# A change to a kernel

A Trainium2 kernel in raw Bass. Each change is traced through the code before it is run; then its result is given, and at the end why.

## The inputs

From the reference program:

~~~python
kernel_name = 'mk_gnn_ffn_d1_gnn_r8_6375b1'
~~~

The reference program's inputs, by name, type and shape:

~~~text
x: float32 [1250, 512]
src: int32 [21250]
dst: int32 [21250]
edge_weight: float32 [21250]
L0_gnn_alpha: float32 [1]
L0_gnn_beta: float32 [1]
L0_gnn_sigma: float32 [1]
L0_ffn_W_ih: float32 [4, 2048, 512]
L0_ffn_W_hh: float32 [4, 2048, 512]
L0_ffn_b_ih: float32 [4, 2048]
L0_ffn_b_hh: float32 [4, 2048]
L0_ffn_W_sel: float32 [4, 1536]
L0_ffn_b_sel: float32 [4]
~~~

## The kernel

This version passes the check below. Parts that the changes do not touch are left out, as marked.

~~~python
import concourse.bass as bass
from concourse import mybir
from contextlib import ExitStack
def gnn_then_selected_lstm(
    nc: bass.Bass,
    x: bass.AP,
    src_main: bass.AP,
    src_tail: bass.AP,
    dst_main: bass.AP,
    dst_tail: bass.AP,
    ew_main: bass.AP,
    ew_tail: bass.AP,
    scalars: bass.AP,
    w_ih: bass.AP,
    w_hh: bass.AP,
    b_ih: bass.AP,
    b_hh: bass.AP,
    w_sel_state: bass.AP,
    w_sel_x: bass.AP,
    out: bass.AP,
):
    f32, f16, i32, u32 = mybir.dt.float32, mybir.dt.float16, mybir.dt.int32, mybir.dt.uint32
    ALU, ACT, AX = mybir.AluOpType, mybir.ActivationFunctionType, mybir.AxisListType
    P = 128
    N, D = x.shape
    RT = -(-N // P)
    NP = RT * P
    LAST = N - (RT - 1) * P
    KC = D // P
    S = w_sel_x.shape[2]
    G = 4
    SUB = D // P
    EC = src_main.shape[1]
    ET = src_tail.shape[0]
    NQ = 4
    ECP = -(-(EC + 1) // NQ) * NQ
    NN = NP * NP
    CW = NN // P + 1
    ITERS = 10
    COLS = [(c, min(512, NP - c)) for c in range(0, NP, 512)]
    TB = 64
    BLOCKS = -(-N // TB)
    UNITS = S * 4 * 4
    SG = S * G
    AHEAD = (BLOCKS - 1) * TB
    EPS = 1e-5
    A, B = 11, 13
    MS, OS = 15, 11
    GATE_SCALE = float(2 ** (A + B + 1))
    PIECES = ((0, 2 * P, 0), (2 * P, P, 3 * P), (3 * P, P, 2 * P))
    WB = 4
    WIT = S * KC * 2 // WB
    adj = [nc.dram_tensor(f"adjacency_{b}", (P * CW,), f32, kind="Internal").ap() for b in range(2)]
    pick_dram = nc.dram_tensor("guessed_sets", (NP,), i32, kind="Internal").ap()
    x1_dram = nc.dram_tensor("x1_rows", (NP, D), f32, kind="Internal").ap()
    ctx = ExitStack()
    with ctx:
        def sb(name, shape, dt, where=ctx):
            return where.enter_context(nc.sbuf_tensor(name, shape, dt))
        def sem(name):
            return ctx.enter_context(nc.semaphore(name))
        ident = sb("ident", [P, P], f32)
        ones = sb("ones", [P, P], f32)
        xT = sb("xT", [P, KC, NP], f32)
# ... lines 65 to 83 left out
        with ExitStack() as graph:
            X = sb("X", [P, RT, D], f32, graph)
            O0 = sb("O0", [P, RT, D], f32, graph)
            O1 = sb("O1", [P, RT, D], f32, graph)
            Adj = sb("Adj", [P, RT, NP], f32, graph)
            Adj1 = sb("Adj1", [P, CW], f32, graph)
            sim = sb("sim", [P, 2, NP], f32, graph)
            not_ident = sb("not_ident", [P, P], f32, graph)
            below = sb("below", [P, P], f32, graph)
# ... lines 93 to 96 left out
            ew = sb("ew", [P, ECP], f32, graph)
# ... lines 98 to 101 left out
            kdiag = sb("kdiag", [P, NQ, P], f32, graph)
            same = sb("same", [P, NQ, P], f32, graph)
            junk = sb("junk", [P, NQ, P], f32, graph)
            earlier = sb("earlier", [P, NQ], f32, graph)
            shift = sb("shift", [P, NQ], f32, graph)
            total = sb("total", [P, NQ, 1], f32, graph)
# ... lines 108 to 113 left out
        O_parts = [o[:, :, :].bitcast(f16).rearrange("p t (a d) -> p a t d", a=2) for o in (O0, O1)]
        adj_words = Adj[:, :, :].rearrange("p t n -> p (t n)")
        XB = adj_words[:, 0:RT * D].rearrange("p (t d) -> p t d", t=RT)
        T = adj_words[:, RT * D:2 * RT * D].rearrange("p (t d) -> p t d", t=RT)
        inv_b = sim[:, 0, :]
        WH = sb("WH", [P, S * KC, 2, 4, D], f16)
        gxb = sb("gxb", [P, 2 * TB, UNITS], f32)
        wst = gxb[:, TB:2 * TB, :].rearrange("p t c -> p (t c)").rearrange("p (b j n) -> p b j n", b=WB, j=2)
        wring = sb("wring", [P, SUB, KC, P], f32)
        wcur = sb("wcur", [P, KC, P], f32)
        xcur = sb("xcur", [P, KC, TB], f32)
        ubias = sb("ubias", [P, UNITS], f32)
        gx_now = sb("gx_now", [P, G * SUB], f32)
# ... lines 127 to 133 left out
        tanc = sb("tanc", [P, SUB], f32)
        hfull = sb("hfull", [P, SUB], f32)
        hparts = sb("hparts", [P, SUB, 2], f16)
        lx_now = sb("lx_now", [P, S], f32)
        owsel = sb("owsel", [P, SUB, S], f32)
        wselT = sb("wselT", [P, 2 * SUB, S], f32)
        lmax = sb("lmax", [1, 1], f32)
        lmark = sb("lmark", [1, S], f32)
        pick = sb("pick", [1, 1], i32)
        hist = xT
        pick_row = sb("pick_row", [1, NP], i32)
        x1_t = wring[:, 0:2, :, :].rearrange("p b k n -> p b (k n)")
        out_t = wring[:, 2:4, :, :].rearrange("p b k n -> p b (k n)")
        ps = ctx.enter_context(nc.psum_tensor("ps", [P, 8, 512], f32))
        gate_ps = ps[:, 0, 0:3 * P]
        ogate_ps = ps[:, 4, 0:P]
        logit_ps = ps[0:1, 1, 0:S]
        unit_ps = ps[:, 3, 0:TB]
        x_in = sem("x_in")
        square_ready = sem("square_ready")
        root_ready = sem("root_ready")
        edges_in = sem("edges_in")
        adj_zeroed = sem("adj_zeroed")
        places_free = [sem(f"places_free{b}") for b in range(NQ)]
        small_in = sem("small_in")
        zero_set = sem("zero_set")
        consts = sem("consts")
        masks = sem("masks")
        v = sem("v")
        a = sem("a")
        scal_mm = sem("scal_mm")
        ab_ready = sem("ab_ready")
        xn_ready = sem("xn_ready")
        trans_mm = sem("trans_mm")
        trans_out = sem("trans_out")
        edge_ready = sem("edge_ready")
        kd_ready = [sem(f"kd_ready{b}") for b in range(NQ)]
        kr_ready = [sem(f"kr_ready{b}") for b in range(NQ)]
        same_ready = [sem(f"same_ready{b}") for b in range(NQ)]
        earlier_ready = [sem(f"earlier_ready{b}") for b in range(NQ)]
        shift_ready = [sem(f"shift_ready{b}") for b in range(NQ)]
        total_mm = [sem(f"total_mm{b}") for b in range(NQ)]
        edge_out = [sem(f"edge_out{b}") for b in range(NQ)]
        places_ready = [sem(f"places_ready{b}") for b in range(NQ)]
        prop_ready = sem("prop_ready")
        scattered = [sem(f"scattered{b}") for b in range(2)]
        adj_in = sem("adj_in")
        adj_sum = sem("adj_sum")
        sim_mm = sem("sim_mm")
        sim_masked = sem("sim_masked")
        sim_exp = sem("sim_exp")
        adj_ready = sem("adj_ready")
        deg_mm = sem("deg_mm")
        prop_mm = sem("prop_mm")
        m_ready = sem("m_ready")
        m_high = sem("m_high")
        m_low = sem("m_low")
        t_ready = sem("t_ready")
        t_high = sem("t_high")
        t_low = sem("t_low")
        x1_ready = sem("x1_ready")
        x1_out = sem("x1_out")
        y_ready = sem("y_ready")
        lx_mm = sem("lx_mm")
        lx_ready = sem("lx_ready")
        lx_out = sem("lx_out")
        graph_free = sem("graph_free")
        proj_mm = sem("proj_mm")
        proj_out = sem("proj_out")
# ... lines 203 to 241 left out
        out_mm = sem("out_mm")
        out_sum = sem("out_sum")
        out_done = [sem(f"out_done{b}") for b in range(2)]
        EIT = ECP // NQ
        NCH = len(COLS)
        TQ = [(q, min(4, RT - q)) for q in range(0, RT, 4)]
        NTQ = KC * len(TQ)
        block = ctx.enter_context(nc.Block())
        @block.sync
        def _(sp):
            sp.wait_ge(zero_set, 1)
            sp.dma_start(X[:, 0:RT - 1, :], x[0:(RT - 1) * P, :].rearrange("(t p) d -> p t d", p=P)).then_inc(x_in, 16)
            sp.dma_start(X[0:LAST, RT - 1, :], x[(RT - 1) * P:N, :]).then_inc(x_in, 16)
            sp.wait_ge(zero_set, 2)
            for b in range(2):
                sp.dma_start(adj[b].rearrange("(p n) -> p n", p=P), Adj1[:, :]).then_inc(adj_zeroed, 16)
            for b in range(2):
                sp.wait_ge(scattered[b], 16 * EIT * (NQ // 2))
            sp.dma_start(Adj[:, :, :], adj[0][0:NN].rearrange("(t p n) -> p t n", p=P, n=NP)).then_inc(adj_in, 16)
            sp.dma_start(Adj1[:, 0:RT * NP].rearrange("p (t n) -> p t n", t=RT),
                         adj[1][0:NN].rearrange("(t p n) -> p t n", p=P, n=NP)).then_inc(adj_in, 16)
            sp.wait_ge(x1_ready, 1)
            sp.dma_start(x1_dram.rearrange("(t p) d -> p t d", p=P), X[:, :, :]).then_inc(x1_out, 16)
            sp.wait_ge(lx_ready, 1)
            sp.dma_start(pick_dram.rearrange("(t p) -> p t", p=P), pick_t[:, :], allow_slow_non_contiguous=True).then_inc(lx_out, 16)
            sp.wait_ge(x1_out, 16)
            sp.wait_ge(graph_free, 1)
            w_units = w_ih.rearrange("p s g (k u n) -> p s g k u n", k=KC, u=SUB)
            order = [0, 1, 3, 2]
            def load_unit(q, g, u):
                sp.dma_start(wring[:, u, :, :], w_units[:, bass.ds(q % S, 1), order[g], :, u, :].rearrange("p a k n -> p (a k) n")
                             ).then_inc(wring_in[u], 16)
            with sp.Fori(0, S) as q:
                for g in range(G):
                    for u in range(SUB):
                        sp.wait_ge(wring_free, sp.snap(q * (G * SUB) + (g * SUB + u + 1)))
                        load_unit(q, g, u)
            sp.wait_ge(lx_out, 16)
            sp.dma_start(pick_row[0:1, :], pick_dram.rearrange("(a t) -> a t", a=1)).then_inc(rows_in, 16)
            sp.wait_ge(wring_free, UNITS + SUB)
            for g in range(G):
                for u in range(SUB):
                    if g > 0:
                        sp.wait_ge(wcur_set, (g - 1) * SUB + u + 1)
                    load_unit(sp.snap(0), g, u)
            with sp.Fori(1, (BLOCKS - 1) * S) as q:
                for g in range(G):
                    for u in range(SUB):
                        sp.wait_ge(wcur_set, sp.snap(q * (G * SUB) + ((g - 1) * SUB + u + 1)))
                        load_unit(q, g, u)
            sp.wait_ge(wcur_set, AHEAD)
            for u in range(SUB):
                sp.wait_ge(wring_in[u], 16 * BLOCKS * SG)
            for t in range(RT):
                b = t % 2
                if t >= 2:
                    sp.wait_ge(out_sum, SUB * (t - 1))
                sp.dma_start(x1_t[:, b, :], x1_dram[t * P:(t + 1) * P, :]).then_inc(x1_back[b], 16)
            for b in range(2):
                sp.wait_ge(out_done[b], 16 * (RT // 2))
        @block.gpsimd
        def _(pool):
# ... lines 304 to 309 left out
            pool.affine_select(out=ident[:, :], in_=ident[:, :], compare_op=ALU.not_equal, fill=1.0, base=0,
                               pattern=[[-1, P]], channel_multiplier=1).then_inc(masks, 1)
            pool.iota(dump_i[:, :], pattern=[[0, 1]], base=NN, channel_multiplier=1).then_inc(masks, 1)
            last_word = pool.alloc_register("last_word")
            pool.reg_mov(last_word, P * CW - 1)
# ... lines 315 to 317 left out
            def scatter(q, n):
                pool.wait_ge(places_ready[q], n)
                pool.wait_ge(edge_out[q], n)
                pool.sem_inc(scatter_seen, 1)
                pool.indirect_dma_start(
                    out=adj[q % 2].rearrange("(n a) -> n a", a=1),
                    out_offset=bass.IndirectOffsetOnAxis(ap=where_[:, q, :], axis=0),
                    in_=total[:, q, :], in_offset=None, compute_op=ALU.add,
                    bounds_check=last_word, oob_is_err=True).then_inc(scattered[q % 2], 16)
            def landed(q, n16):
                pool.wait_ge(scattered[q % 2], n16)
                pool.sem_inc(places_free[q], 1)
# ... lines 330 to 350 left out
            for r in range(RT):
                pool.wait_ge(m_high, r + 1)
                pool.tensor_tensor(M_parts[:, 1, r, :], Adj[:, r, :], M_parts[:, 0, r, :], ALU.subtract).then_inc(m_low, 1)
            def low_part(new, r, n):
                pool.wait_ge(t_high, n)
                pool.tensor_tensor(new[:, 1, r, :], T[:, r, :], new[:, 0, r, :], ALU.subtract).then_inc(t_low, 1)
# ... lines 357 to 378 left out
            def logits_of(t):
                pool.tensor_tensor(lx_now[:, :], lx_t[:, bass.ds(t // P, 1), :].rearrange("p t s -> p (t s)"),
                                   ident[:, bass.ds(t % P, 1)].broadcast_to([P, S]), ALU.mult).then_inc(lx_set, 1)
            logits_of(pool.snap(0))
            def keep_state(t, n):
                pool.wait_ge(h_full, n)
                pool.tensor_copy(hist[:, :, bass.ds(t, 1)].rearrange("p s t -> p (s t)"), hfull[:, :]).then_inc(hist_free, 1)
            def next_logits(t, n):
                pool.wait_ge(logits_mm, n)
                logits_of(pool.snap(t + 1))
# ... lines 389 to 406 left out
        def _(act):
            chain = [0]
            def link(ins):
                chain[0] += 1
                ins.then_inc(a, 1)
                act.wait_ge(a, chain[0])
# ... lines 413 to 417 left out
            act.wait_ge(edge_ready, 1)
            for tile, main, tail in ((src_i, src_main, src_tail), (dst_i, dst_main, dst_tail), (ew, ew_main, ew_tail)):
                act.dma_start(tile[:, 0:EC], main).then_inc(edges_in, 16)
                act.dma_start(tile[0:ET, EC:EC + 1], tail).then_inc(edges_in, 16)
            act.wait_ge(scal_mm, 2)
            act.activation(ab[:, 0:2], scal_b[:, 0:2], ACT.Exp).then_inc(ab_ready, 1)
            act.activation(ab[:, 2:3], scal_b[:, 2:3], ACT.Exp, scale=-2.0).then_inc(ab_ready, 1)
            def take_root(n):
                act.wait_ge(square_ready, n)
                act.activation(root[:, :], square[:, :], ACT.Sqrt).then_inc(root_ready, 1)
            take_root(1)
            take_root(2)
            def evacuate_transposes(first):
                for k in range(KC):
                    for q, (r0, m) in enumerate(TQ):
                        i = first + k * len(TQ) + q
                        act.wait_ge(trans_mm, i + 1)
                        act.activation(xT[:, k, r0 * P:(r0 + m) * P], ps[:, i % 8, 0:m * P], ACT.Copy).then_inc(trans_out, 1)
            evacuate_transposes(0)
            act.wait_ge(ab_ready, 3)
            for r in range(RT):
                for c, (c0, m) in enumerate(COLS):
                    act.wait_ge(sim_mm, NCH * r + c + 1)
                    if c0 <= r * P < c0 + m:
                        act.wait_ge(sim_masked, r + 1)
                    if r >= 2:
                        act.wait_ge(adj_ready, r - 1)
                    act.activation(sim[:, r % 2, c0:c0 + m], ps[:, 2 + 3 * (r % 2) + c, 0:m], ACT.Exp,
                                   scale=ab[:, 3:4]).then_inc(sim_exp, 1)
            for r in range(RT):
                act.wait_ge(m_ready, r + 1)
                act.activation(M_parts[:, 0, r, :], Adj[:, r, :], ACT.Copy).then_inc(m_high, 1)
            def high_part(new, r, n):
                act.wait_ge(t_ready, n)
                act.activation(new[:, 0, r, :], T[:, r, :], ACT.Copy).then_inc(t_high, 1)
            for r in range(RT):
                high_part(O_parts[1], r, r + 1)
            with act.Fori(0, ITERS // 2) as i:
                for half in range(2):
                    for r in range(RT):
                        high_part(O_parts[half], r, act.snap(i * (2 * RT) + (RT + half * RT + r + 1)))
            take_root(3)
            evacuate_transposes(NTQ)
            act.wait_ge(x1_out, 16)
            act.wait_ge(graph_free, 1)
            w_v = w_hh.rearrange("p (c b n) -> p c b n", c=S * KC, b=2)
            def load_half(i, b):
                act.wait_ge(whh_low[b], act.snap(i + 1))
                act.dma_start(wst[:, b, :, :].rearrange("p j n -> p (j n)"),
                              w_v[:, bass.ds(i * (WB // 2) + b // 2, 1), b % 2, :].rearrange("p a n -> p (a n)")).then_inc(whh_in[b], 16)
            def split_halves(i, more):
                for b in range(WB):
# ... lines 470 to 474 left out
                    act.wait_ge(whh_in[b], act.snap(i * 16 + 16))
                    chunk = bass.ds(i * (WB // 2) + b // 2, 1)
                    act.activation(wst[:, b, :, 0:3 * P], wst[:, b, :, 0:3 * P], ACT.Copy, scale=float(2 ** (A - 1))).then_inc(whh_scaled[b], 1)
                    act.activation(wst[:, b, :, 3 * P:D], wst[:, b, :, 3 * P:D], ACT.Copy, scale=float(2 ** A)).then_inc(whh_scaled[b], 1)
# ... lines 479 to 503 left out
            with act.Fori(0, BLOCKS - 1) as b:
                with act.Fori(0, TB) as i:
                    n = gates_of(act.snap(b * TB + i))
                    act.wait_ge(unit_mm, n)
                    act.activation(gxb[:, bass.ds(((b + 1) % 2) * TB, TB), bass.ds(i, 1)].rearrange("p t c -> p (t c)"), unit_ps, ACT.Identity,
                                   scale=gscale[:, bass.ds(i, 1)], bias=ubias[:, bass.ds(i, 1)]).then_inc(unit_out, 1)
                act.wait_ge(unit_out, act.snap(b * TB + (TB + 1)))
                act.sem_inc(block_seen, 1)
            with act.Fori(AHEAD, N) as t:
                gates_of(t)
            for t in range(RT):
                b = t % 2
                rows = P if t < RT - 1 else LAST
                act.wait_ge(out_sum, SUB * (t + 1))
                act.dma_start(out[t * P:t * P + rows, :], out_t[0:rows, b, :]).then_inc(out_done[b], 16)
        @block.vector
        def _(dve):
            chain = [0]
            def link(ins):
                chain[0] += 1
                ins.then_inc(v, 1)
                dve.wait_ge(v, chain[0])
            dve.memset(X[:, RT - 1, :], 0.0).then_inc(zero_set, 1)
            dve.memset(Adj1[:, :], 0.0).then_inc(zero_set, 1)
            dve.memset(ones[:, :], 1.0).then_inc(consts, 1)
            dve.memset(ident[:, :], 0.0).then_inc(consts, 1)
            dve.memset(src_i[:, :], 0)
            dve.memset(dst_i[:, :], 0)
            dve.memset(ew[:, :], 0.0).then_inc(edge_ready, 1)
            for s in range(S):
                link(dve.memset(ramp[:, s:s + 1], float(S - s)))
            dve.wait_ge(scal_mm, 1)
            dve.tensor_copy(scal_b[:, :], ps[:, 7, 0:3 + S]).then_inc(scal_mm, 1)
            dve.wait_ge(ab_ready, 2)
            dve.tensor_scalar(ab[:, 3:4], ab[:, 2:3], 0.25, None, ALU.mult).then_inc(ab_ready, 1)
            roots = [0]
            def inverse_root(to):
                roots[0] += 1
                dve.sem_inc(square_ready, 1)
                dve.wait_ge(root_ready, roots[0])
                link(dve.reciprocal(to[:, :], root[:, :]))
                link(dve.tensor_tensor(newton[:, :], to[:, :], to[:, :], ALU.mult))
                link(dve.tensor_tensor(newton[:, :], newton[:, :], square[:, :], ALU.mult))
                link(dve.tensor_scalar(newton[:, :], newton[:, :], -0.5, 1.5, ALU.mult, ALU.add))
                link(dve.tensor_tensor(to[:, :], to[:, :], newton[:, :], ALU.mult))
            def layernorm_stats():
                for r in range(RT):
                    dve.bn_stats(stats[:, r, :], X[:, r, :]).then_inc(v, 1)
                    chain[0] += 1
                dve.wait_ge(v, chain[0])
                for r in range(RT):
                    dve.bn_aggr(mv[:, r, :], stats[:, r, :]).then_inc(v, 1)
                    chain[0] += 1
                dve.wait_ge(v, chain[0])
                link(dve.tensor_scalar(square[:, :], mv[:, :, 1], EPS, None, ALU.add))
                inverse_root(rstd)
            dve.wait_ge(x_in, 32)
            layernorm_stats()
            for r in range(RT):
                link(dve.tensor_scalar(O0[:, r, :], X[:, r, :], mv[:, r, 0:1], rstd[:, r:r + 1], ALU.subtract, ALU.mult))
                link(dve.scalar_tensor_tensor(out=O1[:, r, :], in0=O0[:, r, :], scalar=1.0, in1=O0[:, r, :],
                                              op0=ALU.mult, op1=ALU.mult, accum_out=sumsq[:, r:r + 1]))
            link(dve.tensor_scalar(square[:, :], sumsq[:, :], 1e-12, None, ALU.max))
            inverse_root(sumsq)
            for r in range(RT):
                dve.tensor_scalar(O1[:, r, :], O0[:, r, :], sumsq[:, r:r + 1], None, ALU.mult).then_inc(xn_ready, 1)
            dve.wait_ge(masks, 4)
            link(dve.tensor_copy(dump_f[:, :], dump_i[:, :]))
            dve.wait_ge(edges_in, 16 * 6)
            link(dve.tensor_copy(src_f[:, :], src_i[:, :]))
            link(dve.tensor_copy(dst_f[:, :], dst_i[:, :]))
            for c in range(EC, ECP):
                link(dve.tensor_copy(key[:, c:c + 1], dump_f[:, :]))
            link(dve.scalar_tensor_tensor(out=key[:, 0:EC], in0=dst_f[:, 0:EC], scalar=float(NP), in1=src_f[:, 0:EC],
                                          op0=ALU.mult, op1=ALU.add))
            link(dve.scalar_tensor_tensor(out=key[0:ET, EC:EC + 1], in0=dst_f[0:ET, EC:EC + 1], scalar=float(NP),
                                          in1=src_f[0:ET, EC:EC + 1], op0=ALU.mult, op1=ALU.add))
            link(dve.tensor_scalar(to_dump[:, :], key[:, :], dump_f[:, 0:1], -1.0, ALU.subtract, ALU.mult))
            with dve.Fori(0, EIT) as i:
                n = dve.snap(i + 1)
                kcol = [key[:, bass.ds(i * NQ + b, 1)] for b in range(NQ)]
                dcol = [to_dump[:, bass.ds(i * NQ + b, 1)] for b in range(NQ)]
                for b in range(NQ):
                    dve.tensor_scalar(kdiag[:, b, :], ident[:, :], kcol[b], None, ALU.mult).then_inc(kd_ready[b], 1)
                for b in range(NQ):
                    dve.wait_ge(kr_ready[b], n)
                    dve.tensor_scalar(same[:, b, :], ps[:, 2 * b, 0:P], kcol[b], None, ALU.is_equal).then_inc(same_ready[b], 1)
                    dve.scalar_tensor_tensor(out=junk[:, b, :], in0=ps[:, 2 * b, 0:P], scalar=kcol[b], in1=below[:, :],
                                             op0=ALU.is_equal, op1=ALU.mult, accum_out=earlier[:, b:b + 1]).then_inc(earlier_ready[b], 1)
                for b in range(NQ):
                    dve.wait_ge(earlier_ready[b], n)
                    dve.scalar_tensor_tensor(out=shift[:, b:b + 1], in0=earlier[:, b:b + 1], scalar=1.0, in1=dcol[b],
                                             op0=ALU.min, op1=ALU.mult).then_inc(shift_ready[b], 1)
                for b in range(NQ):
                    dve.wait_ge(shift_ready[b], n)
                    dve.wait_ge(places_free[b], n)
                    dve.tensor_tensor(where_[:, b, :], shift[:, b:b + 1], kcol[b], ALU.add).then_inc(places_ready[b], 1)
                    dve.wait_ge(total_mm[b], n)
                    dve.tensor_copy(total[:, b, :], ps[:, 2 * b + 1, 0:1]).then_inc(edge_out[b], 1)
            dve.wait_ge(adj_in, 32)
            for r in range(RT):
                dve.tensor_tensor(Adj[:, r, :], Adj[:, r, :], Adj1[:, r * NP:(r + 1) * NP], ALU.add).then_inc(adj_sum, 1)
            for r in range(RT):
                c = r // 4
                q = r * P - COLS[c][0]
                dve.wait_ge(sim_mm, NCH * r + c + 1)
                blk = ps[:, 2 + 3 * (r % 2) + c, q:q + P]
                dve.tensor_tensor(blk, blk, not_ident[:, :], ALU.mult).then_inc(sim_masked, 1)
                dve.wait_ge(adj_sum, r + 1)
                dve.wait_ge(sim_exp, NCH * (r + 1))
                dve.tensor_tensor(Adj[:, r, :], Adj[:, r, :], sim[:, r % 2, :], ALU.mult).then_inc(adj_ready, 1)
            dve.wait_ge(deg_mm, 1)
            for c, (c0, m) in enumerate(COLS):
                link(dve.tensor_scalar(inv_b[:, c0:c0 + m], ps[:, c, 0:m], ab[:, 0:1], ab[:, 1:2], ALU.mult, ALU.add))
            link(dve.tensor_scalar(inv_b, inv_b, ab[:, 0:1], None, ALU.add))
            link(dve.reciprocal(inv_b, inv_b))
            for r in range(RT):
                link(dve.scalar_tensor_tensor(out=junk[:, 0, :], in0=inv_b[:, r * P:(r + 1) * P], scalar=1.0, in1=ident[:, :],
                                              op0=ALU.mult, op1=ALU.mult, accum_out=den[:, r:r + 1]))
            link(dve.tensor_scalar(adn[:, :], den[:, :], ab[:, 0:1], float(2 ** MS), ALU.mult, ALU.mult))
            link(dve.tensor_scalar(bdn[:, :], den[:, :], ab[:, 1:2], float(2 ** OS), ALU.mult, ALU.mult))
            link(dve.tensor_scalar(inv_b, inv_b, ab[:, 0:1], float(2 ** MS), ALU.mult, ALU.mult))
            for r in range(RT):
                link(dve.tensor_tensor(Adj[:, r, :], Adj[:, r, :], inv_b, ALU.mult))
                blk = Adj[:, r, r * P:(r + 1) * P]
                dve.scalar_tensor_tensor(out=blk, in0=ident[:, :], scalar=adn[:, r:r + 1], in1=blk,
                                         op0=ALU.mult, op1=ALU.add).then_inc(m_ready, 1)
            dve.wait_ge(m_low, RT)
            for r in range(RT):
                dve.tensor_scalar(T[:, r, :], O0[:, r, :], float(2 ** OS), None, ALU.mult).then_inc(t_ready, 1)
            for r in range(RT):
                link(dve.tensor_scalar(XB[:, r, :], O0[:, r, :], bdn[:, r:r + 1], None, ALU.mult))
            dve.sem_inc(prop_ready, 1)
            with dve.Fori(0, ITERS // 2) as i:
                for half in range(2):
                    for r in range(RT):
                        dve.wait_ge(prop_mm, dve.snap(i * (2 * RT) + (half * RT + r + 1)))
                        dve.scalar_tensor_tensor(out=T[:, r, :], in0=ps[:, r % 8, :], scalar=float(2.0 ** -MS), in1=XB[:, r, :],
                                                 op0=ALU.mult, op1=ALU.add).then_inc(t_ready, 1)
            dve.wait_ge(t_ready, (ITERS + 1) * RT)
            for r in range(RT):
                link(dve.scalar_tensor_tensor(out=X[:, r, :], in0=T[:, r, :], scalar=float(2.0 ** -OS), in1=X[:, r, :],
                                              op0=ALU.mult, op1=ALU.add))
            dve.sem_inc(x1_ready, 1)
            layernorm_stats()
# ... lines 649 to 678 left out
            with dve.Fori(0, SG) as q:
                for u in range(SUB):
                    unit = dve.snap(q * SUB + u)
                    dve.wait_ge(proj_mm, dve.snap(q * SUB + (u + 1)))
                    dve.tensor_scalar(gxb[:, 0:TB, bass.ds(unit, 1)].rearrange("p t c -> p (t c)"), ps[:, 4 + u, 0:TB],
                                      gscale[:, bass.ds(unit, 1)], ubias[:, bass.ds(unit, 1)], ALU.mult, ALU.add).then_inc(proj_out, 1)
            for b in range(WB):
                dve.wait_ge(whh_low[b], WIT + 1)
# ... lines 687 to 701 left out
            def choose(n):
                dve.wait_ge(logits_mm, n)
                dve.tensor_reduce(lmax[:, :], logit_ps, AX.X, ALU.max).then_inc(lmax_ready, 1)
                dve.wait_ge(lmax_ready, n)
                dve.scalar_tensor_tensor(out=lmark[:, :], in0=logit_ps, scalar=lmax[:, 0:1], in1=ramp[0:1, :],
                                         op0=ALU.is_ge, op1=ALU.mult).then_inc(lmark_ready, 1)
                dve.wait_ge(lmark_ready, n)
                dve.tensor_reduce(pick[:, :], lmark[:, :], AX.X, ALU.max).then_inc(pick_ready, 1)
            def cell(m):
                dve.wait_ge(guess_mm, m)
                dve.wait_ge(settled, m)
                dve.tensor_reduce(hsum[:, :], gate_ps.rearrange("p (c q) -> p c q", q=32), AX.X, ALU.add,
                                  apply_transpose=True).then_inc(turned, 1)
                dve.wait_ge(turned, m)
                dve.wait_ge(gx_set, m)
                dve.tensor_tensor(gates[:, :], hsum[:, :], gx_now[:, 0:3 * SUB], ALU.add).then_inc(gates_ready, 1)
                dve.wait_ge(ogate_mm, m)
                dve.tensor_reduce(osum[:, 0, :], ogate_ps.rearrange("p (c q) -> p c q", q=32), AX.X, ALU.add,
                                  apply_transpose=True).then_inc(oturned, 1)
                dve.wait_ge(oturned, m)
                dve.tensor_tensor(osum[:, 1, :], osum[:, 0, :], gx_now[:, 3 * SUB:4 * SUB], ALU.add).then_inc(osum_ready, 1)
                dve.wait_ge(acts_ready, m)
                dve.scalar_tensor_tensor(out=cprod[:, :], in0=acts[:, 0:2 * SUB], scalar=1.0, in1=acts[:, 2 * SUB:4 * SUB],
                                         op0=ALU.add, op1=ALU.mult).then_inc(cprod_ready, 1)
                dve.wait_ge(cprod_ready, m)
                dve.scalar_tensor_tensor(out=acts[:, 3 * SUB:4 * SUB], in0=cprod[:, SUB:2 * SUB], scalar=0.5, in1=cprod[:, 0:SUB],
                                         op0=ALU.mult, op1=ALU.add).then_inc(c_ready, 1)
                dve.wait_ge(otan_ready, m)
                dve.tensor_scalar(osig[:, :], otan[:, :], 1.0, float(2 ** B), ALU.add, ALU.mult).then_inc(osig_ready, 1)
                dve.wait_ge(hist_free, m)
                dve.scalar_tensor_tensor(out=owsel[:, :, :], in0=otan[:, :].rearrange("p (c a) -> p c a", a=1).broadcast_to([P, SUB, S]),
                                         scalar=1.0, in1=wselT[:, SUB:2 * SUB, :], op0=ALU.add, op1=ALU.mult).then_inc(owsel_ready, 1)
                dve.wait_ge(tanc_ready, m)
                dve.wait_ge(osig_ready, m)
# ... lines 736 to 740 left out
            def step(t):
                m = dve.snap(t + 2)
                cell(m)
                choose(m)
# ... lines 745 to 747 left out
            for t in range(RT):
                b = t % 2
                rows = P if t < RT - 1 else LAST
                if t >= 2:
                    dve.wait_ge(out_done[b], 16 * (t // 2))
                dve.wait_ge(x1_back[b], 16 * (t // 2 + 1))
                dve.wait_ge(out_mm, t + 1)
                x1_v = x1_t[0:rows, b, :].rearrange("p (j s q) -> p s j q", j=4, s=SUB)
                out_v = out_t[0:rows, b, :].rearrange("p (j s q) -> p s j q", j=4, s=SUB)
                for s in range(SUB):
                    dve.scalar_tensor_tensor(out=out_v[:, s, :, :],
                                             in0=ps[0:rows, 2 + b, s * P:(s + 1) * P].rearrange("p (j q) -> p j q", j=4),
                                             scalar=float(2.0 ** -(B + 1)), in1=x1_v[:, s, :, :],
                                             op0=ALU.mult, op1=ALU.add).then_inc(out_sum, 1)
        @block.tensor
        def _(pe):
            pe.wait_ge(consts, 1)
            pe.wait_ge(small_in, 16 * 5)
            nc.tensor.matmul(ps[:, 7, 0:3 + S], ones[0:1, :], scal[0:1, :], start=True, stop=True).then_inc(scal_mm, 1)
            pe.wait_ge(masks, 4)
            pe.wait_ge(scal_mm, 2)
            def transposes(src, first, ready, want):
                for k in range(KC):
                    for q, (r0, m) in enumerate(TQ):
                        i = first + k * len(TQ) + q
                        if i >= 8:
                            pe.wait_ge(trans_out, i - 7)
                        for r in range(r0, r0 + m):
                            if k == 0:
                                pe.wait_ge(ready, r + 1)
                            last = nc.tensor.transpose(ps[:, i % 8, (r - r0) * P:(r - r0 + 1) * P],
                                                       src[:, r, k * P:(k + 1) * P], ident[:, :])
                        last.then_inc(trans_mm, 1)
            transposes(O1, 0, xn_ready, 0)
            pe.wait_ge(trans_out, NTQ)
            with pe.Fori(0, EIT) as i:
                n = pe.snap(i + 1)
                for b in range(NQ):
                    pe.wait_ge(kd_ready[b], n)
                    nc.tensor.matmul(ps[:, 2 * b, 0:P], ones[:, :], kdiag[:, b, :], start=True, stop=True).then_inc(kr_ready[b], 1)
                for b in range(NQ):
                    pe.wait_ge(same_ready[b], n)
                    nc.tensor.matmul(ps[:, 2 * b + 1, 0:1], same[:, b, :], ew[:, bass.ds(i * NQ + b, 1)],
                                     start=True, stop=True).then_inc(total_mm[b], 1)
            for q in range(NQ):
                pe.wait_ge(edge_out[q], EIT)
            for r in range(RT):
                for c, (c0, m) in enumerate(COLS):
                    if r >= 2:
                        pe.wait_ge(sim_exp, NCH * (r - 2) + c + 1)
                    for k in range(KC):
                        last = nc.tensor.matmul(ps[:, 2 + 3 * (r % 2) + c, 0:m], xT[:, k, r * P:(r + 1) * P],
                                                xT[:, k, c0:c0 + m], start=(k == 0), stop=(k == KC - 1))
                    last.then_inc(sim_mm, 1)
            pe.wait_ge(adj_ready, RT)
            for c, (c0, m) in enumerate(COLS):
                for r in range(RT):
                    last = nc.tensor.matmul(ps[:, c, 0:m], ones[:, :], Adj[:, r, c0:c0 + m], start=(r == 0), stop=(r == RT - 1))
            last.then_inc(deg_mm, 1)
            pe.wait_ge(prop_ready, 1)
            with pe.Fori(0, ITERS // 2) as i:
                for half in range(2):
                    old = O_parts[1 - half]
                    for r in range(RT):
                        pe.wait_ge(t_ready, pe.snap(i * (2 * RT) + (half * RT + r + RT - (1 if r < RT - 8 else 7))))
                        for c in range(RT):
                            if r == 0:
                                pe.wait_ge(t_low, pe.snap(i * (2 * RT) + (half * RT + c + 1)))
                            for m_part, o_part in ((0, 0), (0, 1), (1, 0)):
                                last = nc.tensor.matmul(ps[:, r % 8, :], M_parts[:, m_part, c, r * P:(r + 1) * P], old[:, o_part, c, :],
                                                        start=(c == 0 and m_part + o_part == 0), stop=(c == RT - 1 and m_part == 1))
                        last.then_inc(prop_mm, 1)
            transposes(O1, NTQ, y_ready, 0)
            pe.wait_ge(trans_out, 2 * NTQ)
            pe.sem_inc(graph_free, 1)
            for t in range(RT):
                for k in range(KC):
                    last = nc.tensor.matmul(ps[:, 0, t * S:(t + 1) * S], xT[:, k, t * P:(t + 1) * P], wselx[:, k, :],
                                            start=(k == 0), stop=(k == KC - 1))
            last.then_inc(lx_mm, 1)
            pe.wait_ge(lx_ready, 1)
            with pe.Fori(0, SG) as q:
                for u in range(SUB):
                    pe.wait_ge(wring_in[u], pe.snap(q * 16 + 16))
                    pe.sem_inc(pieces_seen, 1)
                    pe.wait_ge(proj_out, pe.snap(q * SUB + (u + 1)))
                    for k in range(KC):
                        last = nc.tensor.matmul(ps[:, 4 + u, 0:TB], wring[:, u, k, :], xT[:, k, 0:TB], start=(k == 0), stop=(k == KC - 1))
                    last.then_inc(proj_mm, 1)
                    pe.wait_ge(proj_mm, pe.snap(q * SUB + (u + 1)))
                    pe.sem_inc(wring_free, 1)
            for b in range(WB):
                pe.wait_ge(whh_low[b], WIT + 1)
            def logits(n):
                pe.wait_ge(lx_set, n)
                nc.tensor.matmul(logit_ps, ones[:, 0:1], lx_now[:, :], start=True, stop=False)
                pe.wait_ge(c_ready, n)
                for k in range(SUB):
                    nc.tensor.matmul(logit_ps, acts[:, 3 * SUB + k:3 * SUB + k + 1], wselT[:, k, :], start=False, stop=False)
                pe.wait_ge(tanc_ready, n)
                pe.wait_ge(owsel_ready, n)
                for k in range(SUB):
                    last = nc.tensor.matmul(logit_ps, tanc[:, k:k + 1], owsel[:, k, :], start=False, stop=(k == SUB - 1))
                last.then_inc(logits_mm, 1)
            def cell_products(s, done):
                for k in range(KC):
                    for part in range(2):
                        for j in range(4):
                            last = nc.tensor.matmul(gate_ps[32 * j:32 * j + 2, :], hparts[:, k, :], WH[:, s * KC + k, part, j, 0:3 * P],
                                                    start=(k == 0 and part == 0), stop=(k == KC - 1 and part == 1),
                                                    tile_position=(0, 32 * j))
                last.then_inc(done, 1)
            def output_products(s):
                for k in range(KC):
                    for part in range(2):
                        for j in range(4):
                            last = nc.tensor.matmul(ogate_ps[32 * j:32 * j + 2, :], hparts[:, k, :], WH[:, s * KC + k, part, j, 3 * P:4 * P],
                                                    start=(k == 0 and part == 0), stop=(k == KC - 1 and part == 1),
                                                    tile_position=(0, 32 * j))
                last.then_inc(ogate_mm, 1)
            def of_set(value, work):
                with pe.If_lt(value, 3):
                    with pe.If_lt(value, 2):
                        work(3)
                    with pe.Else():
                        work(2)
                with pe.Else():
                    with pe.If_lt(value, 4):
                        work(1)
                    with pe.Else():
                        work(0)
# ... lines 879 to 886 left out
                def guessed(s):
                    logits(n)
                    pe.wait_ge(h_ready, n)
                    cell_products(s, guess_mm)
                    pe.reg_load(guess_next, pick_row[0:1, bass.ds(t + 1, 1)])
                    pe.wait_ge(pick_ready, n)
                    pe.sem_inc(pick_seen, 1)
                    pe.reg_load(chosen, pick[0:1, 0:1])
                    with pe.If_eq(chosen, S - s):
                        pe.sem_inc(settled, 1)
                        output_products(s)
                def repeated(s):
                    cell_products(s, settled)
                    output_products(s)
# ... lines 901 to 903 left out
            with pe.Fori(0, AHEAD) as t:
# ... lines 905 to 907 left out
                for k in range(KC):
                    last = nc.tensor.matmul(unit_ps, wcur[:, k, :], xcur[:, k, :], start=(k == 0), stop=(k == KC - 1))
                last.then_inc(unit_mm, 1)
            with pe.Fori(AHEAD, N) as t:
                step(t, pe.snap(t + 1))
            pe.wait_ge(hist_free, N + 2)
            for t in range(RT):
# ... lines 915 to 917 left out
                for s in range(SUB):
                    last = nc.tensor.transpose(ps[0:rows, 2 + t % 2, s * P:(s + 1) * P], hist[:, s, t * P:t * P + rows], ident[:, :])
                last.then_inc(out_mm, 1)
def kernel(**inputs):
    import numpy as np
# ... lines 923 to 926 left out
    P, D, S = 128, get["x"].shape[1], get["L0_ffn_W_ih"].shape[0]
# ... lines 928 to 930 left out
    def cut(a):
        return a[:main].reshape(P, main // P), a[main:].reshape(edges - main, 1)
    def by_unit(a):
        a = a.reshape(S, 4, 4, 4, 32)[::-1, order]
        return a.transpose(2, 4, 0, 1, 3).reshape(P, S * 16)
# ... lines 936 to 958 left out
    for name, a in arrays.items():
        a = np.ascontiguousarray(a)
        given[f"in_{name}"] = a
        args.append(nc.dram_tensor(f"in_{name}", a.shape, mb.dt.from_np(a.dtype), kind="ExternalInput").ap())
    out = nc.dram_tensor("out_rows", get["x"].shape, mb.dt.from_np(get["x"].dtype), kind="ExternalOutput").ap()
# ... lines 964 to 967 left out
~~~

## The check

Each version is built for the chip and then run in the instruction-level simulator with its race detector on. The run must end, and the outputs must be finite and agree with the reference within bounds. A version can fail by a data race, a semaphore race, a deadlock, NaN or inf, wrong values, a read of memory that it has not written, or a refusal by the build. The simulator fills memory that was never written with NaN and refuses most reads of bytes that still belong to an earlier tile. The race detector takes semaphore waits and drains, with what follows from them, as order. Queue order serves between TensorE's matmuls and transposes, except in the row-tile case below; on another engine it does not order a compute instruction's write after an earlier compute instruction's read, whatever the distance. It also counts as data races, when nothing orders them, two engines on one PSUM bank and 32-partition quadrant, reads included; two matmuls from different row tiles of one tiling mode into one bank and quadrant; and two Pool instructions in which different Q7 cores both read or both write the same 16 partitions, the cores being counted from each operand's start partition. A wait on an engine's compute instruction covers its earlier compute instructions. Most reads of SBUF or PSUM bytes last written under another tensor's name are refused, padding included.

## Change 1, to the kernel above

~~~diff
--- before.py
+++ after.py
@@ -149,6 +149,8 @@
         ogate_ps = ps[:, 4, 0:P]
         logit_ps = ps[0:1, 1, 0:S]
         unit_ps = ps[:, 3, 0:TB]
+        key_ps = [ps[:, 0, b * P:(b + 1) * P] for b in range(NQ)]
+        total_ps = [ps[:, 1, b:b + 1] for b in range(NQ)]
         x_in = sem("x_in")
         square_ready = sem("square_ready")
         root_ready = sem("root_ready")
@@ -177,10 +179,11 @@
         places_ready = [sem(f"places_ready{b}") for b in range(NQ)]
         prop_ready = sem("prop_ready")
         scattered = [sem(f"scattered{b}") for b in range(2)]
-        adj_in = sem("adj_in")
+        adj_in = [sem(f"adj_in{r}") for r in range(RT)]
         adj_sum = sem("adj_sum")
         sim_mm = sem("sim_mm")
         sim_masked = sem("sim_masked")
+        diag_set = sem("diag_set")
         sim_exp = sem("sim_exp")
         adj_ready = sem("adj_ready")
         deg_mm = sem("deg_mm")
@@ -257,9 +260,12 @@
                 sp.dma_start(adj[b].rearrange("(p n) -> p n", p=P), Adj1[:, :]).then_inc(adj_zeroed, 16)
             for b in range(2):
                 sp.wait_ge(scattered[b], 16 * EIT * (NQ // 2))
-            sp.dma_start(Adj[:, :, :], adj[0][0:NN].rearrange("(t p n) -> p t n", p=P, n=NP)).then_inc(adj_in, 16)
-            sp.dma_start(Adj1[:, 0:RT * NP].rearrange("p (t n) -> p t n", t=RT),
-                         adj[1][0:NN].rearrange("(t p n) -> p t n", p=P, n=NP)).then_inc(adj_in, 16)
+            rows = [one[0:NN].rearrange("(t p n) -> p t n", p=P, n=NP) for one in adj]
+            for r in range(RT):
+                sp.dma_start(Adj1[:, r * NP:(r + 1) * NP], rows[0][:, r, :]).then_inc(adj_in[r], 16)
+                if r >= 2:
+                    sp.wait_ge(adj_sum, r - 1)
+                sp.dma_start(sim[:, r % 2, :], rows[1][:, r, :]).then_inc(adj_in[r], 16)
             sp.wait_ge(x1_ready, 1)
             sp.dma_start(x1_dram.rearrange("(t p) d -> p t d", p=P), X[:, :, :]).then_inc(x1_out, 16)
             sp.wait_ge(lx_ready, 1)
@@ -438,11 +444,7 @@
             for r in range(RT):
                 for c, (c0, m) in enumerate(COLS):
                     act.wait_ge(sim_mm, NCH * r + c + 1)
-                    if c0 <= r * P < c0 + m:
-                        act.wait_ge(sim_masked, r + 1)
-                    if r >= 2:
-                        act.wait_ge(adj_ready, r - 1)
-                    act.activation(sim[:, r % 2, c0:c0 + m], ps[:, 2 + 3 * (r % 2) + c, 0:m], ACT.Exp,
+                    act.activation(Adj[:, r, c0:c0 + m], ps[:, 2 + 3 * (r % 2) + c, 0:m], ACT.Exp,
                                    scale=ab[:, 3:4]).then_inc(sim_exp, 1)
             for r in range(RT):
                 act.wait_ge(m_ready, r + 1)
@@ -587,8 +589,8 @@
                     dve.tensor_scalar(kdiag[:, b, :], ident[:, :], kcol[b], None, ALU.mult).then_inc(kd_ready[b], 1)
                 for b in range(NQ):
                     dve.wait_ge(kr_ready[b], n)
-                    dve.tensor_scalar(same[:, b, :], ps[:, 2 * b, 0:P], kcol[b], None, ALU.is_equal).then_inc(same_ready[b], 1)
-                    dve.scalar_tensor_tensor(out=junk[:, b, :], in0=ps[:, 2 * b, 0:P], scalar=kcol[b], in1=below[:, :],
+                    dve.tensor_scalar(same[:, b, :], key_ps[b], kcol[b], None, ALU.is_equal).then_inc(same_ready[b], 1)
+                    dve.scalar_tensor_tensor(out=junk[:, b, :], in0=key_ps[b], scalar=kcol[b], in1=below[:, :],
                                              op0=ALU.is_equal, op1=ALU.mult, accum_out=earlier[:, b:b + 1]).then_inc(earlier_ready[b], 1)
                 for b in range(NQ):
                     dve.wait_ge(earlier_ready[b], n)
@@ -599,19 +601,21 @@
                     dve.wait_ge(places_free[b], n)
                     dve.tensor_tensor(where_[:, b, :], shift[:, b:b + 1], kcol[b], ALU.add).then_inc(places_ready[b], 1)
                     dve.wait_ge(total_mm[b], n)
-                    dve.tensor_copy(total[:, b, :], ps[:, 2 * b + 1, 0:1]).then_inc(edge_out[b], 1)
-            dve.wait_ge(adj_in, 32)
-            for r in range(RT):
-                dve.tensor_tensor(Adj[:, r, :], Adj[:, r, :], Adj1[:, r * NP:(r + 1) * NP], ALU.add).then_inc(adj_sum, 1)
-            for r in range(RT):
-                c = r // 4
-                q = r * P - COLS[c][0]
-                dve.wait_ge(sim_mm, NCH * r + c + 1)
-                blk = ps[:, 2 + 3 * (r % 2) + c, q:q + P]
+                    dve.tensor_copy(total[:, b, :], total_ps[b]).then_inc(edge_out[b], 1)
+            dve.wait_ge(sim_exp, NCH * RT)
+            for r in range(RT):
+                blk = Adj[:, r, r * P:(r + 1) * P]
                 dve.tensor_tensor(blk, blk, not_ident[:, :], ALU.mult).then_inc(sim_masked, 1)
+            for r in range(RT):
+                blk = Adj[:, r, r * P:(r + 1) * P]
+                dve.wait_ge(sim_masked, r + 1)
+                dve.tensor_tensor(blk, blk, ident[:, :], ALU.add).then_inc(diag_set, 1)
+            for r in range(RT):
+                dve.wait_ge(adj_in[r], 32)
+                dve.tensor_tensor(Adj1[:, r * NP:(r + 1) * NP], Adj1[:, r * NP:(r + 1) * NP], sim[:, r % 2, :], ALU.add).then_inc(adj_sum, 1)
                 dve.wait_ge(adj_sum, r + 1)
-                dve.wait_ge(sim_exp, NCH * (r + 1))
-                dve.tensor_tensor(Adj[:, r, :], Adj[:, r, :], sim[:, r % 2, :], ALU.mult).then_inc(adj_ready, 1)
+                dve.wait_ge(diag_set, r + 1)
+                dve.tensor_tensor(Adj[:, r, :], Adj[:, r, :], Adj1[:, r * NP:(r + 1) * NP], ALU.mult).then_inc(adj_ready, 1)
             dve.wait_ge(deg_mm, 1)
             for c, (c0, m) in enumerate(COLS):
                 link(dve.tensor_scalar(inv_b[:, c0:c0 + m], ps[:, c, 0:m], ab[:, 0:1], ab[:, 1:2], ALU.mult, ALU.add))
@@ -780,25 +784,26 @@
                         last.then_inc(trans_mm, 1)
             transposes(O1, 0, xn_ready, 0)
             pe.wait_ge(trans_out, NTQ)
-            with pe.Fori(0, EIT) as i:
-                n = pe.snap(i + 1)
+            def similarity(r, c):
+                c0, m = COLS[c]
+                if r >= 2:
+                    pe.wait_ge(sim_exp, NCH * (r - 2) + c + 1)
+                for k in range(KC):
+                    last = nc.tensor.matmul(ps[:, 2 + 3 * (r % 2) + c, 0:m], xT[:, k, r * P:(r + 1) * P],
+                                            xT[:, k, c0:c0 + m], start=(k == 0), stop=(k == KC - 1))
+                last.then_inc(sim_mm, 1)
+            for i in range(EIT):
                 for b in range(NQ):
-                    pe.wait_ge(kd_ready[b], n)
-                    nc.tensor.matmul(ps[:, 2 * b, 0:P], ones[:, :], kdiag[:, b, :], start=True, stop=True).then_inc(kr_ready[b], 1)
+                    pe.wait_ge(kd_ready[b], i + 1)
+                    nc.tensor.matmul(key_ps[b], ones[:, :], kdiag[:, b, :], start=True, stop=True).then_inc(kr_ready[b], 1)
                 for b in range(NQ):
-                    pe.wait_ge(same_ready[b], n)
-                    nc.tensor.matmul(ps[:, 2 * b + 1, 0:1], same[:, b, :], ew[:, bass.ds(i * NQ + b, 1)],
+                    pe.wait_ge(same_ready[b], i + 1)
+                    nc.tensor.matmul(total_ps[b], same[:, b, :], ew[:, i * NQ + b:i * NQ + b + 1],
                                      start=True, stop=True).then_inc(total_mm[b], 1)
+                if i < RT * NCH:
+                    similarity(i // NCH, i % NCH)
             for q in range(NQ):
                 pe.wait_ge(edge_out[q], EIT)
-            for r in range(RT):
-                for c, (c0, m) in enumerate(COLS):
-                    if r >= 2:
-                        pe.wait_ge(sim_exp, NCH * (r - 2) + c + 1)
-                    for k in range(KC):
-                        last = nc.tensor.matmul(ps[:, 2 + 3 * (r % 2) + c, 0:m], xT[:, k, r * P:(r + 1) * P],
-                                                xT[:, k, c0:c0 + m], start=(k == 0), stop=(k == KC - 1))
-                    last.then_inc(sim_mm, 1)
             pe.wait_ge(adj_ready, RT)
             for c, (c0, m) in enumerate(COLS):
                 for r in range(RT):
~~~

### Trace

1. The hunks in order.
- Hunk 1: new views `key_ps[b] = ps[:, 0, b*P:(b+1)*P]` (four 128-column slices of bank 0) and `total_ps[b] = ps[:, 1, b:b+1]` (four columns of bank 1).
- Hunk 2: `adj_in` becomes one semaphore per row tile; new semaphore `diag_set`.
- Hunk 3 (sync): the adjacency loads go row by row, `adj[0]` into `Adj1`, `adj[1]` into `sim[:, r % 2, :]`, with a wait on `adj_sum`.
- Hunk 4 (act): `Exp` now writes `Adj[:, r, c0:c0+m]`; the waits on `sim_masked` and `adj_ready` go.
- Hunk 5 (dve): `same` and `junk` read `key_ps[b]` instead of bank `2*b`.
- Hunk 6 (dve): `total` reads `total_ps[b]`; the diagonal is repaired in `Adj` after all the exponentials; the sum and the product move to `Adj1`.
- Hunk 7 (pe): the edge loop is unrolled, writes `key_ps` and `total_ps`, and takes one `similarity` per trip; the separate similarity loop goes.

2. Bank layout. Before the change, lane b had bank `2*b` for keys and bank `2*b+1` for totals, so each lane owned two banks. After it, all four key slices lie in bank 0, columns 0-127, 128-255, 256-383 and 384-511, on all 128 partitions. All four totals lie in bank 1, columns 0 to 3. The Trainium skill, page "PSUM — Partial Sum Buffer", states that two engines on one bank and quadrant collide even at different addresses, and that guarding must go by bank and quadrant. The check counts the same as a data race.

3. Bank 0, trip i = 0. TensorE issues, for b = 0..3:
`pe.wait_ge(kd_ready[b], i + 1)` then `matmul(key_ps[b], ...)` with `.then_inc(kr_ready[b], 1)`.
VectorE issues four `kdiag` writes, each raising `kd_ready[b]` to 1, then for b = 0:
`dve.wait_ge(kr_ready[0], n)` with n = 1, and two reads of `key_ps[0]` (into `same` and `junk`).
Question: is the read of `key_ps[0]` ordered with the matmul into `key_ps[1]`?
- Read after matmul: `kr_ready[0] >= 1` is met by matmul 0. It covers matmul 0 and earlier TensorE work, not matmul 1, which comes later in the queue.
- Matmul after read: matmul 1 waits only for `kd_ready[1] >= 1`, raised by the second `kdiag` write, which precedes the read in the VectorE stream. TensorE's first wait on `same_ready[0]` stands after all four key matmuls.
Neither direction holds. The VectorE reads of bank 0, partitions 0-127, are unordered with matmuls 1, 2 and 3 into bank 0, partitions 0-127. This is a PSUM bank conflict on the first trip.

4. The same pattern for the other lanes: the read of `key_ps[1]` after `kr_ready[1] >= 1` is unordered with matmuls 2 and 3, and the read of `key_ps[2]` with matmul 3. Only `key_ps[3]` is clear within the trip, since `kr_ready[3]` covers all four. Across trips, matmul 0 of trip 1 waits for `kd_ready[0] >= 2`, raised by a VectorE instruction later than all reads of trip 0, and the check lets that wait cover the earlier ones. A middle trip and the last trip, i = EIT-1, repeat the fault of step 3 with n = i+1.

5. Bank 1, trip 0. The matmul into `total_ps[b]` waits for `same_ready[b] >= 1`. The copy of `total_ps[0]` waits for `total_mm[0] >= 1`. Before it VectorE has waited on `kr_ready[0..3]`, `earlier_ready`, `shift_ready[0]` and `places_free[0]`. None of the printed increments of these follows total matmul 1: `kr_ready` comes from earlier matmuls, the middle two from VectorE itself. The Pool lines that call `landed` are left out; on trip 0 `places_free[0]` must be met before any scatter of that lane. So the copy from bank 1 is unordered with total matmuls 1 to 3, a second conflict, later in the trip than step 3.

6. Similarity banks. `2 + 3*(r % 2) + c` gives banks 2-4 for even r and 5-7 for odd r when NCH is at most 3. These are disjoint from banks 0 and 1. The transposes that used all eight banks are evacuated first: `pe.wait_ge(trans_out, NTQ)`. The `scal_b` copy from bank 7 is covered by `pe.wait_ge(scal_mm, 2)`. Reuse of a bank at row r waits for `sim_exp >= NCH*(r-2)+c+1`, the exponential that read that bank two rows earlier, so ScalarE and TensorE are kept apart there.

7. Count of similarity calls. One call is made per trip while `i < RT*NCH`, and VectorE later needs `sim_exp >= NCH*RT`. This needs EIT >= RT*NCH, otherwise the run hangs. The inequality is not worked out here. A hang here would come after the whole edge loop, later than step 3.

8. Cycle check inside the loop. TensorE waits on `sim_exp`; ScalarE waits on `ab_ready >= 3` and `sim_mm`. `ab_ready` receives two ScalarE increments and one VectorE increment, before the edge loop. `act.wait_ge(ab_ready, 3)` therefore needs all three. From the edge loop ScalarE waits only on `sim_mm`, and the `sim_exp` count that TensorE waits for needs only the `sim_mm` counts raised two rows earlier, so no cycle forms.

9. Writers of the new reads. `Adj[:, r, :]` is written whole by the exponentials over `COLS`, and `dve.wait_ge(sim_exp, NCH * RT)` precedes its first read. The mask and the addition of `ident` are chained by `sim_masked >= r+1`, and the product by `diag_set >= r+1`. The diagonal becomes 0 + 1 = 1, which equals exp(0) of the old masked form. `ident` and `not_ident` were waited for by `dve.wait_ge(masks, 4)`. All operands are fp32 in SBUF from partition 0, legal for VectorE.

10. Row loads. `adj_in[r]` takes two DMAs, 16 each, and the wait is for the full 32. For r = 0 and 1 the slots of `sim` are fresh. For r = 2, `adj_sum >= 1` means row 0's addition has read `sim[:, 0, :]`; for r = RT-1, `adj_sum >= RT-2` covers row RT-3, the same slot. `adj_sum` counts one engine's increments. The write into `Adj1` follows the zeroing DMAs that read it through `scattered`, by way of the wait on `adj_zeroed`, which is not among the printed lines. The later write of `inv_b = sim[:, 0, :]` follows `deg_mm`, which follows `adj_ready >= RT`. The semaphore count grows by RT.

11. Weighing. The bank 0 conflict of step 3 rests on printed lines only, arises on trip 0, and is a missing order on every schedule. The bank 1 conflict follows in the same trip. The possible shortfall of step 7 comes later and is unproven. The forecast is a data race on PSUM bank 0 between the VectorE read of `key_ps[0]` and the matmul into `key_ps[1]`.

Verdict before the run: it fails with a data race (chance of passing: 3 in 100).

### Result

The version failed with a data race.

~~~text
PsumBankConflict: PSUM bank conflict (core 0): DVE READ(ps) and the earlier PE WRITE(ps) both use PSUM bank 0, partitions 0-31, and nothing orders them: the earlier instruction is PE instruction #44 and engine DVE is only synchronized with PE instructions through #42.
Prior Instruction I-2478 :  PE Matmult wait:S[kd_ready2]>=1 out=[dt.float32@ps_set+256:[[4096, 128], [1, 128]]] in=[dt.float32@kdiag_set+256:[[512, 128], [1, 128]], dt.float32@ones_set:[[128, 128], [1, 128]]] start_tensor_calc=True stop_tensor_calc=True tile_size=(128, 128) tile_position=(0, 0)  update:S[kr_ready2]++1
Current Instruction I-1753 : DVE TensorScalarPtr wait:S[kr_ready0]>=R[DVE_tmp_1750] out=[dt.float32@same_set:[[512, 128], [1, 128]]] in=[dt.float32@ps_set:[[4096, 128], [1, 128]], dt.float32@key_set:R[DVE_tmp_1727][[168, 128], [1, 1]]] op0=AluOpType.is_equal reverse0=False op1=AluOpType.bypass reverse1=False apply_transpose=False is_tensor_scalar_addr=False is_scalar_tensor_tensor=False is_tensor_tensor_scan=False negate_second_output=False  update:S[same_ready0]++1
~~~

## Trying a fix

Step 3 found it: DVE's `same` read of `key_ps[0]`, behind `kr_ready0`, knows PE only through #42, while #44 is the matmul into `key_ps[2]` (`ps_set+256`). Step 5's bank 1 needs the same cure: each reader waits for lane NQ - 1's matmul.

~~~diff
--- before.py
+++ after.py
@@ -589,5 +589,5 @@
                     dve.tensor_scalar(kdiag[:, b, :], ident[:, :], kcol[b], None, ALU.mult).then_inc(kd_ready[b], 1)
                 for b in range(NQ):
-                    dve.wait_ge(kr_ready[b], n)
+                    dve.wait_ge(kr_ready[NQ - 1], n)
                     dve.tensor_scalar(same[:, b, :], key_ps[b], kcol[b], None, ALU.is_equal).then_inc(same_ready[b], 1)
                     dve.scalar_tensor_tensor(out=junk[:, b, :], in0=key_ps[b], scalar=kcol[b], in1=below[:, :],
@@ -601,5 +601,5 @@
                     dve.wait_ge(places_free[b], n)
                     dve.tensor_tensor(where_[:, b, :], shift[:, b:b + 1], kcol[b], ALU.add).then_inc(places_ready[b], 1)
-                    dve.wait_ge(total_mm[b], n)
+                    dve.wait_ge(total_mm[NQ - 1], n)
                     dve.tensor_copy(total[:, b, :], total_ps[b]).then_inc(edge_out[b], 1)
             dve.wait_ge(sim_exp, NCH * RT)
~~~

Lane 3's matmul covers lanes 0 to 2, and the next trip's matmuls wait on DVE increments behind the reads. No cycle forms: all `kdiag` and `same` writes precede those waits. The message's key row of 168 gives EIT = 42; NCH at most 3 bounds RT * NCH by 36, so step 7 holds. Left-out lines and values remain the risk. Chance of passing: 88 in 100.

The patched version passed the check.

The pass confirms that two waits on lane `NQ - 1` suffice in the simulator; the patched version was not run on a chip. The patch cures the fault but gives up the overlap of early lanes' reads with later lanes' matmuls. No run tested the `total_mm` hunk alone. The forecast's "all `kdiag` and `same` writes precede those waits" is wrong: the `same` writes follow the `kr_ready` wait and precede only the `total_mm` wait.

## Why change 1 failed

The rule: two engines on one bank and quadrant need an order even at disjoint columns. The check applies it, and the Trainium skill, page "PSUM — Partial Sum Buffer", agrees. The same waits stood in the original kernel, protected by a bank of its own per lane (`2 * b`, and `2 * b + 1` for the totals).

A chip would be harmed when the accesses overlap: the skill reports status 1004 and wrong data for colliding reads (not run).

The trace in hindsight. Step 3 decided it: it tested both directions of order for the read of `key_ps[0]` against matmuls 1, 2 and 3; the message names matmul 2, where step 11 named matmul 1. One description in step 1 was false: only the sum moves to `Adj1`, while the product reads `Adj1` and is still written to `Adj`; nothing in the forecast rests on it.

The second conflict, step 5, was not reported by the failing run. The patched version orders it with the wait on `total_mm[NQ - 1]`, so the pass does not show what that conflict alone would have done. Step 5 leaned on left-out Pool lines for `places_free`, step 10 on the unprinted `adj_zeroed` wait.

Step 7's doubt is settled: EIT is 42, and the patched version keeps the same loop bound and ends. That pass also clears step 10's row loads, in the simulator only.

To carry over. When a change packs several lanes' matmul outputs into one PSUM bank, check that every matmul into that bank and quadrant is ordered either before or after each read there by another engine, not only the matmul for the read's own columns. Per-lane semaphores that sufficed with one bank per lane may leave the other lanes' matmuls without that order.
